# A change to a kernel

A Trainium2 kernel in Tile for eight cores. Each change is traced through the code before it is run; then its result is given, and at the end why.

## The inputs

From the reference program:

~~~python
kernel_name = 'mk_seq_preln_d1_jaxref_r4_f66671'
~~~

The reference program's inputs, by name, type and shape, before any split over the cores:

~~~text
L0_attn_x: bfloat16 [2, 2048, 256]
L0_attn_Wq: bfloat16 [256, 256]
L0_attn_bq: bfloat16 [256]
L0_attn_Wk: bfloat16 [256, 256]
L0_attn_bk: bfloat16 [256]
L0_attn_Wv: bfloat16 [256, 256]
L0_attn_bv: bfloat16 [256]
L0_attn_Wo: bfloat16 [256, 256]
L0_attn_bo: bfloat16 [256]
L0_ffn_w_gate: bfloat16 [704, 256]
L0_ffn_w_up: bfloat16 [704, 256]
L0_ffn_w_down: bfloat16 [256, 704]
~~~

## The kernel

This version passes the check below. Lines that stand in the diff are not repeated here, as marked.

~~~python
import math
import numpy as np
import ml_dtypes
import concourse.bass as bass
import concourse.tile as tile
from concourse import mybir
from concourse.libnrt import get_dma_mask_from_physical, logical_to_physical_core_id
BF = mybir.dt.bfloat16
F32 = mybir.dt.float32
I32 = mybir.dt.int32
I16 = mybir.dt.int16
OP = mybir.AluOpType
AF = mybir.ActivationFunctionType
AX = mybir.AxisListType
POOL = mybir.EngineType.Pool
T = 2048
D = 256
NB = 4
GROUP8 = [list(range(8))]
def input_shard_spec():
    return {
        "L0_attn_x": ("core_a", None, None),
        "L0_attn_Wq": (("core_b", "hbm"), None),
        "L0_attn_Wk": (("core_b", "hbm"), None),
        "L0_attn_Wv": (("core_b", "hbm"), None),
        "L0_attn_bq": (("core_b", "hbm"),),
        "L0_attn_bk": (("core_b", "hbm"),),
        "L0_attn_bv": (("core_b", "hbm"),),
        "L0_ffn_w_gate": (("core_a", "core_b", "hbm"), None),
        "L0_ffn_w_up": (("core_a", "core_b", "hbm"), None),
        "L0_ffn_w_down": (("core_a", "core_b", "hbm"), None),
    }
def _consts():
    bf = ml_dtypes.bfloat16
    ident = np.eye(128, dtype=np.float32)
    perm = np.zeros((128, 128), np.float32)
    fold = np.zeros((128, 128), np.float32)
    for h in range(4):
        for r in range(16):
            perm[h * 16 + r, 32 * h + r] = 1.0
            if r < 8:
                perm[h * 16 + r + 8, 32 * h + 16 + r] = -1.0
            else:
                perm[h * 16 + r - 8, 32 * h + 16 + r] = 1.0
            fold[32 * h + r, 32 * h + r] = 1.0
            fold[32 * h + 16 + r, 32 * h + r] = 1.0
    hb = np.zeros((128, 4), np.float32)
    for i in range(64):
        hb[i, i // 16] = 1.0 / 16
    e0 = np.zeros((128, 128), np.float32)
    e0[0] = 1.0
    kk, qq = np.meshgrid(np.arange(128), np.arange(128), indexing="ij")
    neg = np.where(kk > qq, -1e6, 0.0)
    zer = np.zeros((128, 128), np.float32)
    cb = np.concatenate([ident, perm, fold, e0, neg, zer, hb], axis=1).astype(bf)
    pos = np.arange(1, T + 1, dtype=np.float64)
    theta = 2500.0 ** (-2.0 * np.arange(8) / 16)
    rope = np.zeros((128, T), np.float64)
    for h in range(4):
        for r in range(16):
            rope[32 * h + r] = np.cos(pos * theta[r % 8])
            rope[32 * h + 16 + r] = np.sin(pos * theta[r % 8])
    g = -4 * 0.55 * np.sqrt(2 * np.log(pos)) / 3
    cf = np.zeros((128, 20), np.float32)
    cf[:, :16] = g.reshape(16, 128).T
    cf[16::32, 16] = 1.0
    cf[:, 17] = -0.5
# ... lines 68 to 75 stand in the diff
    cb_d = nc.inline_tensor(cb_np, name="cb")
    rope_d = nc.inline_tensor(rope_np, name="rope")
    cf_d = nc.inline_tensor(cf_np, name="cf")
    pid = nc.sync.partition_id()
    tok0 = (pid & 3) * 128
    with (
        tc.sbuf_pool(name="const", bufs=1) as cp,
        tc.sbuf_pool(name="work", bufs=2) as wp,
        tc.sbuf_pool(name="pp", bufs=6) as pp,
        tc.psum_pool(name="psS", bufs=2) as psS,
        tc.psum_pool(name="psO", bufs=1) as psO,
        tc.psum_pool(name="psM", bufs=3) as psM,
    ):
        cb = cp.tile([128, 772], BF, name="cb_s")
        rope = cp.tile([128, T], BF, name="rope_s")
        cf = cp.tile([128, 20], F32, name="cf_s")
        xt = [cp.tile([128, 4, D], BF, name=f"xt{j}") for j in range(NB)]
        xres = cp.tile([128, NB, D], BF, name="xres")
        wnat = cp.tile([64, 3, D], BF, name="wnat")
        brow = cp.tile([128, 128], BF, name="brow")
        bcol = cp.tile([64, 2], BF, name="bcol")
        bo_r = cp.tile([128, D], BF, name="bo_r")
        xrb = cp.tile([128, NB, D], F32, name="xrb")
        wo_n = cp.tile([128, 2, 256], BF, name="wo_n")
        wt = cp.tile([128, 688], BF, name="wt")
        ct = cp.tile([128, 16, 128], BF, name="ct")
        vx = [cp.tile([128, 4, 4, 32], BF, name=f"vx{j}") for j in range(NB)]
        qT = [[cp.tile([128, 512], BF, name=f"qT{j}{w}") for w in range(2)] for j in range(NB)]
        kT = [cp.tile([128, 512], BF, name=f"kT{j}") for j in range(NB)]
        yall = [cp.tile([128, D], BF, name=f"yall{j}") for j in range(NB)]
        oall = [cp.tile([128, 8, D], BF, name=f"oall{j}") for j in range(NB)]
        wall = cp.tile([128, 8, 608], BF, name="wall")
        piece = cp.tile([128, 608], BF, name="piece")
        ident = cb[:, 0:128]
        perm = cb[0:64, 128:256]
        fold = cb[:, 256:384]
        e0 = cb[:, 384:512]
        neg = cb[:, 512:640]
        zer = cb[:, 640:768]
        hb = cb[0:64, 768:772]
        nhalf = cf[:, 17:18]
        def xblk(j):
            return x[0, j * 512 : (j + 1) * 512, :].rearrange("(t p) f -> p t f", p=128)
        nc.vector.memset(brow[:], 0.0)
        nc.sync.dma_start(out=xt[0][:], in_=xblk(0))
        nc.scalar.dma_start(out=cb[:], in_=cb_d[:])
        for i, n in enumerate(("q", "k", "v")):
            nc.scalar.dma_start(out=wnat[:, i, :], in_=ins[f"L0_attn_W{n}"][:, :])
        nc.sync.dma_start(out=cf[:], in_=cf_d[:])
        for i, n in enumerate(("q", "k")):
            nc.sync.dma_start(
                out=bcol[:, i : i + 1], in_=ins[f"L0_attn_b{n}"][:].rearrange("(p o) -> p o", o=1)
            )
        nc.sync.dma_start(out=brow[0:1, 0:64], in_=ins["L0_attn_bv"][:].rearrange("(o p) -> o p", o=1))
        nc.sync.dma_start(out=brow[0:1, 64:128], in_=ins["L0_attn_bq"][:].rearrange("(o p) -> o p", o=1))
        nc.sync.dma_start(out=rope[:, 0:512], in_=rope_d[:, 0:512])
        nc.sync.dma_start(out=xt[1][:], in_=xblk(1))
        nc.sync.dma_start(out=rope[:, 512:T], in_=rope_d[:, 512:T])
        nc.sync.dma_start(out=xt[2][:], in_=xblk(2))
        nc.sync.dma_start(out=xt[3][:], in_=xblk(3))
        nc.gpsimd.memset(wt[64:128, 0:512], 0.0)
        nc.sync.dma_start(out=wt[0:88, 0:256], in_=ins["L0_ffn_w_gate"][:, :])
        nc.sync.dma_start(out=wt[0:88, 256:512], in_=ins["L0_ffn_w_up"][:, :])
        nc.sync.dma_start(
            out=wt[:, 512:688], in_=ins["L0_ffn_w_down"][:, :].rearrange("r (c k) -> (r c) k", c=4)
        )
        nc.sync.dma_start(
            out=wo_n[:], in_=ins["L0_attn_Wo"][:, :].rearrange("(a p) f -> p a f", p=128)
        )
        nc.sync.dma_start(
            out=bo_r[:], in_=ins["L0_attn_bo"][:].rearrange("(o p) -> o p", o=1).to_broadcast([128, D])
        )
        for j in range(NB):
            nc.sync.dma_start(out=xres[:, j, :], in_=x[0, bass.ds(tok0 + j * 512, 128), :])
        nc.gpsimd.memset(ct[:, 0:4, :], 0.0)
        for j in range(NB):
            nc.gpsimd.memset(vx[j][:], 1.0)
        nc.gpsimd.memset(ct[:, 4:16, :], 0.0)
        with tc.collective(
            replica_groups=GROUP8,
            shared_outs=[wall[:], *[t[:] for t in yall], *[t[:] for t in oall]],
            sems=1 + 2 * NB,
        ) as cc:
            wsem, ysem, osem = cc.sems[0], cc.sems[1 : 1 + NB], cc.sems[1 + NB :]
            obank = {}
            olist = {}
            pend = []
            def stats(src, n, tag):
# ... lines 164 to 171 stand in the diff
                nc.gpsimd.tensor_scalar(
                    out=ve[:], in0=mv[:, :, 1], scalar1=1e-5, scalar2=1.0, op0=OP.add, op1=OP.mult
                )
                rs = wp.tile([128, n], F32, name=f"rs{tag}")
                nc.gpsimd.tensor_tensor(out=rs[:], in0=ve[:], in1=nhalf.to_broadcast([128, n]), op=OP.pow)
# ... lines 177 to 183 stand in the diff
            wqk = cp.tile([128, 2, 2, 128], BF, name="wqk")
            wvq = cp.tile([128, 2, 128], BF, name="wvq")
            bext = cp.tile([128, 8], F32, name="bext")
            gk = cp.tile([128, 16, 4], F32, name="gk")
            def proj_weights():
# ... lines 189 to 195 stand in the diff
                nc.scalar.copy(out=wqk[:], in_=p1[:])
# ... lines 197 to 230 stand in the diff
                    op=OP.mult,
                )
            lnst = {}
            def ln_stats(j):
                lnst[j] = stats(xt[j], 4, "a")
                lnst[j] = (lnst[j], rstd(lnst[j], 4, "a"))
# ... lines 237 to 243 stand in the diff
                yield
                xT = wp.tile([128, 2, 512], BF, name="xT")
# ... lines 246 to 270 stand in the diff
                vdst = vx[j][:, :, :, 0:16]
                vsrc = pv[:, :, 0:64].rearrange("p t (h d) -> p t h d", h=4)
# ... lines 273 to 280 stand in the diff
                trs = {}
# ... lines 282 to 315 stand in the diff
            def scores(j, kt, p):
                q0 = max(0, (kt - 4 * j) * 128)
# ... lines 318 to 324 stand in the diff
                        skip_group_check=True,
# ... lines 326 to 332 stand in the diff
                pr = pp.tile([128, 2, 512], BF, name="p")
                nc.scalar.activation(out=pr[:, :, q0:512], in_=s[:, :, q0:512], func=AF.Exp, scale=0.25)
                return pr
            def av():
                j, kt, prs = pend.pop(0)
                q0 = max(0, (kt - 4 * j) * 128)
                last = kt == 4 * j + 3
                if kt == 0:
# ... lines 341 to 370 stand in the diff
                send_y(j, y)
                yield
            def targets(arm, ranks):
                res = []
                for r in ranks:
                    phys = logical_to_physical_core_id(arm.logical - arm.logical % 8 + r, arm.node_id_4)
                    res.append((phys % 8, get_dma_mask_from_physical(int(arm) % 128, phys)))
                return res
            def send_y(j, y):
                for arm in tc.SwitchCoreId([POOL], n=128):
                    me = arm.logical % 8
                    b, g = me // 4, me % 4
                    tr = []
                    for s, (pnc, _) in enumerate(targets(arm, [4 * b + s for s in range(4)])):
                        tr.append(
                            bass.RemoteDMATransfer(
                                dma_engine_mask=0xF << (4 * ((s - g) % 4)),
                                src=y[:, s, :],
                                dst=bass.Dst(
                                    yall[j][:, g * 64 : g * 64 + 64], rid=arm.pa.rid, pnc=pnc, write_sem=ysem[j].sem
                                ),
                            )
                        )
                    cc.remote_dma_fused(tr)
                cc.wait_inc(ysem[j], 16, acquire=[yall[j][:]])
            def send_o(j):
                ot = olist[j]
                for arm in tc.SwitchCoreId([POOL, mybir.EngineType.SP], n=128):
                    me = arm.logical % 8
                    ((pnc, mask),) = targets(arm, [0])
                    cc.remote_dma(
                        oall[j][:, me, :], ot[:], remote_sem=osem[j], pid=pnc, routing_id=arm.pa.rid,
                        dma_engine_mask=mask,
                    )
                    if me == 0:
                        total = 0
                        for r in range(8):
                            pr = logical_to_physical_core_id(arm.logical + r, arm.node_id_4)
                            total += bin(get_dma_mask_from_physical(pr, int(arm) % 128)).count("1")
                        cc.wait_inc(osem[j], total, acquire=[oall[j][:]])
                        for b in range(2):
                            nc.sync.dma_start(
                                out=out[b, j * 512 : j * 512 + 512, :].rearrange("(g p) f -> p g f", g=4),
                                in_=oall[j][:, 4 * b : 4 * b + 4, :],
                            )
# ... lines 416 to 478 stand in the diff
            def ffn_weights():
                wq = cp.tile([128, 688], BF, name="wq")
                yield from quant_exact(wt[:], 43, wq[:])
# ... lines 482 to 498 stand in the diff
                inc = cc.remote_dma_broadcast_einops(
                    wall[:], piece[:], remote_sem=wsem, repeat="R p f -> S p R f"
                )
                cc.wait_inc(wsem, inc, acquire=[wall[:]])
                yield
            woT = cp.tile([128, 2, D], BF, name="woT")
            def wo_prep():
# ... lines 506 to 513 stand in the diff
                yield
# ... lines 515 to 558 stand in the diff
                        gu.append(pg[:].rearrange("p r i -> p (r i)"))
                    if not act:
                        yield
# ... lines 562 to 648 stand in the diff
~~~

## The check

Each version is built for the chip and then run in the instruction-level simulator with its race detector on. The run must end, and the outputs must be finite and agree with the reference within bounds. A version can fail by a data race, a semaphore race, a deadlock, NaN or inf, wrong values, a read of memory that it has not written, or a refusal by the build. The simulator fills memory that was never written with NaN and refuses most reads of bytes that still belong to an earlier tile. Tile gives a tile its slot at its first write; tiles of one tag take their slots in the order in which the code first writes them, while other ready work may be reordered; a deadlock over slots is found when the kernel is built. The race detector takes semaphore waits and drains, with what follows from them, as order. Queue order serves between TensorE's matmuls and transposes, except in the row-tile case below; on another engine it does not order a compute instruction's write after an earlier compute instruction's read, whatever the distance. It also counts as data races, when nothing orders them, two engines on one PSUM bank and 32-partition quadrant, reads included; two matmuls from different row tiles of one tiling mode into one bank and quadrant; and two Pool instructions in which different Q7 cores both read or both write the same 16 partitions, the cores being counted from each operand's start partition. A wait on an engine's compute instruction covers its earlier compute instructions. Most reads of SBUF or PSUM bytes last written under another tensor's name are refused, padding included.

## Change 1, to the kernel above

~~~diff
--- before.py
+++ after.py
@@ -68,8 +68,37 @@
     for h in range(4):
         cf[32 * h : 32 * h + 32, 18 + h % 2] = 1.0
     return cb, rope.astype(bf), cf
+class _Counted:
+    def __init__(self, eng, kind):
+        self._eng, self._kind, self.ns = eng, kind, 0.0
+    def take(self):
+        ns, self.ns = self.ns, 0.0
+        return ns
+    def __getattr__(self, name):
+        fn = getattr(self._eng, name)
+        def call(*args, **kw):
+            o = kw.get("out", args[0] if args else None)
+            src = kw.get("in_", kw.get("in0", kw.get("rhs", o)))
+            n = src.free_size() if self._kind == "pe" else max(o.free_size(), src.free_size())
+            if self._kind == "pe":
+                self.ns += 0.55 * (128 if name == "transpose" else n) + 5
+            else:
+                fast = o.dtype == BF and (src.dtype == BF or name == "tensor_scalar")
+                rate = 1.05
+                if name in ("tensor_copy", "tensor_scalar", "tensor_single_scalar") and fast:
+                    rate = 0.6
+                elif name == "tensor_tensor" and fast:
+                    rate = 0.6
+                self.ns += 70 + rate * n
+            return fn(*args, **kw)
+        return call
+class _Thread:
+    def __init__(self, gen, ready=0.0):
+        self.gen, self.ready, self.done = gen, ready, False
 def kernel(tc, ins, outs):
     nc = tc.nc
+    V = _Counted(nc.vector, "dve")
+    PE = _Counted(nc.tensor, "pe")
     out = outs[0]
     x = ins["L0_attn_x"]
     cb_np, rope_np, cf_np = _consts()
@@ -164,8 +193,8 @@
                 st = wp.tile([128, n, 6], F32, name=f"st{tag}")
                 mv = wp.tile([128, n, 2], F32, name=f"mv{tag}")
                 for t in range(n):
-                    nc.vector.bn_stats(out=st[:, t, :], in_=src[:, t, :])
-                    nc.vector.bn_aggr(out=mv[:, t, :], in_=st[:, t, :])
+                    V.bn_stats(out=st[:, t, :], in_=src[:, t, :])
+                    V.bn_aggr(out=mv[:, t, :], in_=st[:, t, :])
                 return mv
             def rstd(mv, n, tag):
                 ve = wp.tile([128, n], F32, name=f"ve{tag}")
@@ -177,7 +206,7 @@
                 return rs
             def normed(src, mv, rs, n, xh):
                 for t in range(n):
-                    nc.vector.tensor_scalar(
+                    V.tensor_scalar(
                         out=xh[:, t, :], in0=src[:, t, :], scalar1=mv[:, t, 0:1], scalar2=rs[:, t : t + 1],
                         op0=OP.subtract, op1=OP.mult,
                     )
@@ -189,7 +218,7 @@
                 p1 = psM.tile([128, 2, 2, 128], F32, name="m")
                 for i in range(2):
                     for kt in range(2):
-                        nc.tensor.matmul(
+                        PE.matmul(
                             p1[:, i, kt, :], lhsT=wnat[:, i, kt * 128 : kt * 128 + 128], rhs=perm,
                             start=True, stop=True,
                         )
@@ -197,34 +226,34 @@
                 p2 = psM.tile([128, 2, 2, 64], F32, name="m")
                 for kt in range(2):
                     for w, i in ((0, 2), (1, 0)):
-                        nc.tensor.matmul(
+                        PE.matmul(
                             p2[:, kt, w, :], lhsT=wnat[:, i, kt * 128 : kt * 128 + 128],
                             rhs=ident[0:64, 0:64], start=True, stop=True,
                         )
                 nc.scalar.copy(out=wvq[:].rearrange("p k (w o) -> p k w o", w=2), in_=p2[:])
                 kl1 = wp.tile([64, 1], F32, name="kl1")
-                nc.vector.tensor_reduce(
+                V.tensor_reduce(
                     out=kl1[:], in_=wnat[:, 1, :], axis=AX.X, op=OP.add, apply_absolute_value=True
                 )
                 kab = wp.tile([64, 1], F32, name="kab")
-                nc.vector.tensor_reduce(
+                V.tensor_reduce(
                     out=kab[:], in_=bcol[:, 1:2], axis=AX.X, op=OP.max, apply_absolute_value=True
                 )
                 kv = wp.tile([64, 1], BF, name="kv")
-                nc.vector.scalar_tensor_tensor(
+                V.scalar_tensor_tensor(
                     out=kv[:], in0=kl1[:], scalar=1.2533 / 16, in1=kab[:], op0=OP.mult, op1=OP.add
                 )
                 p3 = psM.tile([128, 8], F32, name="m")
                 for i in range(2):
-                    nc.tensor.matmul(
+                    PE.matmul(
                         p3[:, i : i + 1], lhsT=perm, rhs=bcol[:, i : i + 1], start=True, stop=True
                     )
-                nc.tensor.matmul(
+                PE.matmul(
                     p3[:, 4:8], lhsT=kv[:, 0:1].to_broadcast([64, 128]), rhs=hb, start=True, stop=True
                 )
-                nc.vector.tensor_copy(out=bext[:, 0:2], in_=p3[:, 0:2])
-                nc.vector.tensor_copy(out=bext[:, 4:8], in_=p3[:, 4:8])
-                nc.vector.tensor_tensor(
+                V.tensor_copy(out=bext[:, 0:2], in_=p3[:, 0:2])
+                V.tensor_copy(out=bext[:, 4:8], in_=p3[:, 4:8])
+                V.tensor_tensor(
                     out=gk[:],
                     in0=cf[:, 0:16].unsqueeze(2).to_broadcast([128, 16, 4]),
                     in1=bext[:, 4:8].unsqueeze(1).to_broadcast([128, 16, 4]),
@@ -237,7 +266,7 @@
             def project(j, act):
                 if j not in lnst:
                     ln_stats(j)
-                    yield
+                    yield 1500
                 mv, rs = lnst[j]
                 xh = wp.tile([128, 4, D], BF, name="xh")
                 normed(xt[j], mv, rs, 4, xh)
@@ -246,25 +275,25 @@
                 pt = psM.tile([128, 2, 512], BF, name="m")
                 for t in range(4):
                     for kt in range(2):
-                        nc.tensor.transpose(
+                        PE.transpose(
                             pt[:, kt, t * 128 : t * 128 + 128], xh[:, t, kt * 128 : kt * 128 + 128], ident
                         )
                 if act:
                     nc.scalar.copy(out=xT[:, 0, :], in_=pt[:, 0, :])
-                    nc.vector.tensor_copy(out=xT[:, 1, :], in_=pt[:, 1, :])
+                    V.tensor_copy(out=xT[:, 1, :], in_=pt[:, 1, :])
                 else:
-                    nc.vector.tensor_copy(out=xT[:], in_=pt[:])
+                    V.tensor_copy(out=xT[:], in_=pt[:])
                 yield
                 pv = psM.tile([128, 4, 128], F32, name="m")
                 for t in range(4):
                     for kt in range(2):
-                        nc.tensor.matmul(
+                        PE.matmul(
                             pv[:, t, :], lhsT=xT[:, kt, t * 128 : t * 128 + 128], rhs=wvq[:, kt, :],
                             start=(kt == 0), stop=False,
                         )
-                    nc.tensor.matmul(pv[:, t, :], lhsT=e0, rhs=brow[:], start=False, stop=True)
+                    PE.matmul(pv[:, t, :], lhsT=e0, rhs=brow[:], start=False, stop=True)
                 qm = wp.tile([128, 4, 4], F32, name="qm")
-                nc.vector.tensor_reduce(
+                V.tensor_reduce(
                     out=qm[:], in_=pv[:, :, 64:128].rearrange("p t (h d) -> p t h d", h=4),
                     axis=AX.X, op=OP.max, apply_absolute_value=True,
                 )
@@ -273,8 +302,8 @@
                 if act:
                     nc.scalar.copy(out=vdst, in_=vsrc)
                 else:
-                    nc.vector.tensor_copy(out=vdst, in_=vsrc)
-                nc.vector.tensor_tensor(
+                    V.tensor_copy(out=vdst, in_=vsrc)
+                V.tensor_tensor(
                     out=ct[:, 4 * j : 4 * j + 4, 16::32], in0=qm[:], in1=gk[:, 4 * j : 4 * j + 4, :], op=OP.mult
                 )
                 yield
@@ -282,34 +311,34 @@
                 for i in (1, 0):
                     pq = psM.tile([128, 512], F32, name="m")
                     for kt in range(2):
-                        nc.tensor.matmul(
+                        PE.matmul(
                             pq[:], lhsT=wqk[:, i, kt, :], rhs=xT[:, kt, :], start=(kt == 0), stop=(kt == 1)
                         )
                     trs[i] = wp.tile([128, 512], BF, name=f"tr{i}")
-                    nc.vector.scalar_tensor_tensor(
+                    V.scalar_tensor_tensor(
                         out=trs[i][:], in0=pq[:], scalar=bext[:, i : i + 1],
                         in1=rope[:, j * 512 : j * 512 + 512], op0=OP.add, op1=OP.mult,
                     )
                     yield
                 pf = psM.tile([128, 512], F32, name="m")
-                nc.tensor.matmul(pf[:], lhsT=fold, rhs=trs[1][:], start=True, stop=True)
+                PE.matmul(pf[:], lhsT=fold, rhs=trs[1][:], start=True, stop=True)
                 if act:
                     nc.scalar.activation(out=kT[j][:], in_=pf[:], func=AF.Identity, bias=cf[:, 16:17])
                 else:
-                    nc.vector.tensor_scalar(
+                    V.tensor_scalar(
                         out=kT[j][:], in0=pf[:], scalar1=cf[:, 16:17], scalar2=None, op0=OP.add
                     )
                 if not act:
                     yield
                 pf = psM.tile([128, 512], F32, name="m")
-                nc.tensor.matmul(pf[:], lhsT=fold, rhs=trs[0][:], start=True, stop=False)
+                PE.matmul(pf[:], lhsT=fold, rhs=trs[0][:], start=True, stop=False)
                 for t in range(4):
-                    nc.tensor.matmul(
+                    PE.matmul(
                         pf[:, t * 128 : t * 128 + 128], lhsT=ct[:, 4 * j + t, :], rhs=ident,
                         start=False, stop=(t == 3),
                     )
                 for w in range(2):
-                    nc.vector.tensor_scalar(
+                    V.tensor_scalar(
                         out=qT[j][w][:], in0=pf[:], scalar1=cf[:, 18 + w : 19 + w], scalar2=None, op0=OP.mult
                     )
                 yield
@@ -318,7 +347,7 @@
                 s = psS.tile([128, 2, 512], F32, name="s")
                 for hh in range(2):
                     r = 64 * hh
-                    nc.tensor.matmul(
+                    PE.matmul(
                         s[:, hh, q0:512],
                         lhsT=kT[kt // 4][r : r + 64, (kt % 4) * 128 : (kt % 4) * 128 + 128],
                         rhs=qT[j][p][r : r + 64, q0:512], start=True, stop=(kt < 4 * j), tile_position=(r, 0),
@@ -326,7 +355,7 @@
                     )
                 if kt >= 4 * j:
                     for hh in range(2):
-                        nc.tensor.matmul(
+                        PE.matmul(
                             s[:, hh, q0 : q0 + 128], lhsT=ident, rhs=neg, start=False, stop=True,
                             skip_group_check=True,
                         )
@@ -341,30 +370,30 @@
                     obank[j] = psO.tile([128, 512], F32, name="o")
                 o = obank[j]
                 for h in range(4):
-                    nc.tensor.matmul(
+                    PE.matmul(
                         o[32 * h : 32 * h + 32, q0:512], lhsT=vx[kt // 4][:, kt % 4, h, :],
                         rhs=prs[h % 2][:, h // 2, q0:512], start=(kt == 0), stop=last,
                         tile_position=(0, 32 * h), skip_group_check=True,
                     )
                 if last:
-                    urgent.append(ynorm(j))
+                    urgent.append(_Thread(ynorm(j), clk["pe"] + 500))
             def ynorm(j):
                 o = obank[j]
                 oT = wp.tile([128, 512], BF, name="oT")
                 if j == NB - 1:
                     nc.scalar.copy(out=oT[:, 0:256], in_=o[:, 0:256])
-                    nc.vector.tensor_copy(out=oT[:, 256:512], in_=o[:, 256:512])
+                    V.tensor_copy(out=oT[:, 256:512], in_=o[:, 256:512])
                 else:
-                    nc.vector.tensor_copy(out=oT[:], in_=o[:])
+                    V.tensor_copy(out=oT[:], in_=o[:])
                 yield
                 po = psM.tile([128, 4, 128], BF, name="m")
                 for qt in range(4):
-                    nc.tensor.transpose(po[:, qt, :], oT[:, qt * 128 : qt * 128 + 128], ident)
+                    PE.transpose(po[:, qt, :], oT[:, qt * 128 : qt * 128 + 128], ident)
                 of = po[:].rearrange("p a (h d) -> p (a h) d", d=32)
                 rl = wp.tile([128, 16], F32, name="rl")
-                nc.vector.reciprocal(out=rl[:], in_=of[:, :, 16])
+                V.reciprocal(out=rl[:], in_=of[:, :, 16])
                 y = wp.tile([128, 4, 64], BF, name="y")
-                nc.vector.tensor_tensor(
+                V.tensor_tensor(
                     out=y[:].rearrange("p a (h d) -> p (a h) d", d=16), in0=of[:, :, 0:16],
                     in1=rl[:].unsqueeze(2).to_broadcast([128, 16, 16]), op=OP.mult,
                 )
@@ -416,63 +445,69 @@
             def quant_exact(src, nb, dst):
                 v = src.rearrange("p (n e) -> p n e", e=16)
                 am = wp.tile([128, nb], F32, name="wam")
-                nc.vector.tensor_reduce(out=am[:], in_=v, axis=AX.X, op=OP.max, apply_absolute_value=True)
+                V.tensor_reduce(out=am[:], in_=v, axis=AX.X, op=OP.max, apply_absolute_value=True)
                 sc = wp.tile([128, nb], F32, name="wsc")
-                nc.vector.tensor_scalar(
+                V.tensor_scalar(
                     out=sc[:], in0=am[:], scalar1=1.0 / 6, scalar2=1e-12, op0=OP.mult, op1=OP.max
                 )
                 inv = wp.tile([128, nb], F32, name="winv")
-                nc.vector.reciprocal(out=inv[:], in_=sc[:])
-                nc.vector.tensor_scalar(
+                V.reciprocal(out=inv[:], in_=sc[:])
+                V.tensor_scalar(
                     out=inv[:], in0=inv[:], scalar1=1.0 - 2.0**-22, scalar2=None, op0=OP.mult
                 )
                 xn = wp.tile([128, nb, 16], F32, name="wxn")
                 yield
-                nc.vector.tensor_tensor(
+                V.tensor_tensor(
                     out=xn[:], in0=v, in1=inv[:].unsqueeze(2).to_broadcast([128, nb, 16]), op=OP.mult
                 )
                 ex = wp.tile([128, nb, 16], F32, name="wex")
-                nc.vector.tensor_single_scalar(
+                V.tensor_single_scalar(
                     out=ex[:].bitcast(I32), in_=xn[:].bitcast(I32), scalar=0x7F800000, op=OP.bitwise_and
                 )
                 yield
-                nc.vector.tensor_scalar(
+                V.tensor_scalar(
                     out=ex[:], in0=ex[:], scalar1=1.0, scalar2=1.5 * 2.0**22, op0=OP.max, op1=OP.mult
                 )
-                nc.vector.tensor_tensor(out=xn[:], in0=xn[:], in1=ex[:], op=OP.add)
-                yield
-                nc.vector.tensor_tensor(out=xn[:], in0=xn[:], in1=ex[:], op=OP.subtract)
-                nc.vector.tensor_tensor(
+                V.tensor_tensor(out=xn[:], in0=xn[:], in1=ex[:], op=OP.add)
+                yield
+                V.tensor_tensor(out=xn[:], in0=xn[:], in1=ex[:], op=OP.subtract)
+                V.tensor_tensor(
                     out=dst.rearrange("p (n e) -> p n e", e=16), in0=xn[:],
                     in1=sc[:].unsqueeze(2).to_broadcast([128, nb, 16]), op=OP.mult,
                 )
             def quant(src, nb, dst, tag):
                 v = src.rearrange("p (n e) -> p n e", e=16)
                 am = wp.tile([128, nb], F32, name=f"am{tag}")
-                nc.vector.tensor_reduce(out=am[:], in_=v, axis=AX.X, op=OP.max, apply_absolute_value=True)
+                V.tensor_reduce(out=am[:], in_=v, axis=AX.X, op=OP.max, apply_absolute_value=True)
+                yield
                 sc = wp.tile([128, nb], BF, name=f"sc{tag}")
-                nc.vector.tensor_scalar(
+                V.tensor_scalar(
                     out=sc[:], in0=am[:], scalar1=1.0 / 6, scalar2=1e-12, op0=OP.mult, op1=OP.max
                 )
                 inv = wp.tile([128, nb], BF, name=f"inv{tag}")
+                yield
                 with nc.allow_low_precision(reason="the block scale multiplies bf16 data"):
-                    nc.vector.reciprocal(out=inv[:], in_=sc[:])
+                    V.reciprocal(out=inv[:], in_=sc[:])
+                yield
                 xn = wp.tile([128, nb, 16], BF, name=f"xn{tag}")
-                nc.vector.tensor_tensor(
+                V.tensor_tensor(
                     out=xn[:], in0=v, in1=inv[:].unsqueeze(2).to_broadcast([128, nb, 16]), op=OP.mult
                 )
+                yield
                 ex = wp.tile([128, nb, 16], BF, name=f"ex{tag}")
-                if nb > 16:
-                    yield
-                nc.vector.tensor_single_scalar(
+                V.tensor_single_scalar(
                     out=ex[:].bitcast(I16), in_=xn[:].bitcast(I16), scalar=0x7F80, op=OP.bitwise_and
                 )
-                nc.vector.tensor_scalar(
+                yield
+                V.tensor_scalar(
                     out=ex[:], in0=ex[:], scalar1=1.0, scalar2=96.0, op0=OP.max, op1=OP.mult
                 )
-                nc.vector.tensor_tensor(out=xn[:], in0=xn[:], in1=ex[:], op=OP.add)
-                nc.vector.tensor_tensor(out=xn[:], in0=xn[:], in1=ex[:], op=OP.subtract)
-                nc.vector.tensor_tensor(
+                yield
+                V.tensor_tensor(out=xn[:], in0=xn[:], in1=ex[:], op=OP.add)
+                yield
+                V.tensor_tensor(out=xn[:], in0=xn[:], in1=ex[:], op=OP.subtract)
+                yield
+                V.tensor_tensor(
                     out=dst.rearrange("p (n e) -> p n e", e=16), in0=xn[:],
                     in1=sc[:].unsqueeze(2).to_broadcast([128, nb, 16]), op=OP.mult,
                 )
@@ -482,17 +517,17 @@
                 yield
                 pt = psM.tile([128, 4, 128], BF, name="m")
                 for i in range(4):
-                    nc.tensor.transpose(pt[:, i, 0:88], wq[0:88, i * 128 : i * 128 + 128], ident[0:88, 0:88])
-                nc.vector.tensor_copy(
+                    PE.transpose(pt[:, i, 0:88], wq[0:88, i * 128 : i * 128 + 128], ident[0:88, 0:88])
+                V.tensor_copy(
                     out=piece[:, 0:352].rearrange("p (i o) -> p i o", i=4), in_=pt[:, :, 0:88]
                 )
                 yield
                 pd = psM.tile([128, 2, 128], BF, name="m")
                 for hf in range(2):
-                    nc.tensor.transpose(pd[0:88, hf, :], wq[:, 512 + hf * 88 : 600 + hf * 88], ident)
+                    PE.transpose(pd[0:88, hf, :], wq[:, 512 + hf * 88 : 600 + hf * 88], ident)
                 nc.gpsimd.memset(piece[64:128, 352:608], 0.0)
                 for hf in range(2):
-                    nc.vector.tensor_copy(
+                    V.tensor_copy(
                         out=piece[0:88, 352 + hf * 128 : 480 + hf * 128].rearrange("p (c r) -> p c r", c=4),
                         in_=pd[0:88, hf, :].rearrange("p (r c) -> p c r", c=4),
                     )
@@ -506,8 +541,8 @@
                 po = psM.tile([128, 2, 2, 128], BF, name="m")
                 for kt in range(2):
                     for a in range(2):
-                        nc.tensor.transpose(po[:, kt, a, :], wo_n[:, a, kt * 128 : kt * 128 + 128], ident)
-                nc.vector.tensor_copy(out=woT[:].rearrange("p k (a o) -> p k a o", a=2), in_=po[:])
+                        PE.transpose(po[:, kt, a, :], wo_n[:, a, kt * 128 : kt * 128 + 128], ident)
+                V.tensor_copy(out=woT[:].rearrange("p k (a o) -> p k a o", a=2), in_=po[:])
                 nc.gpsimd.tensor_tensor(
                     out=xrb[:], in0=xres[:], in1=bo_r[:].unsqueeze(1).to_broadcast([128, NB, D]), op=OP.add
                 )
@@ -515,44 +550,47 @@
             def evac2(dst, src, both):
                 if both:
                     nc.scalar.copy(out=dst[:, 0, :], in_=src[:, 0, :])
-                    nc.vector.tensor_copy(out=dst[:, 1, :], in_=src[:, 1, :])
+                    V.tensor_copy(out=dst[:, 1, :], in_=src[:, 1, :])
                 else:
-                    nc.vector.tensor_copy(out=dst[:], in_=src[:])
+                    V.tensor_copy(out=dst[:], in_=src[:])
             def ffn(j):
                 act = j == NB - 1
                 py = psM.tile([128, 2, 128], BF, name="m")
                 for kt in range(2):
-                    nc.tensor.transpose(py[:, kt, :], yall[j][:, kt * 128 : kt * 128 + 128], ident)
+                    PE.transpose(py[:, kt, :], yall[j][:, kt * 128 : kt * 128 + 128], ident)
                 yT = wp.tile([128, 2, 128], BF, name="yT")
                 evac2(yT, py, act)
                 yield
                 po = psM.tile([128, D], F32, name="m")
                 for kt in range(2):
-                    nc.tensor.matmul(po[:], lhsT=yT[:, kt, :], rhs=woT[:, kt, :], start=(kt == 0), stop=(kt == 1))
+                    PE.matmul(po[:], lhsT=yT[:, kt, :], rhs=woT[:, kt, :], start=(kt == 0), stop=(kt == 1))
                 x1 = wp.tile([128, 1, D], F32, name="x1")
-                nc.vector.tensor_tensor(out=x1[:, 0, :], in0=po[:], in1=xrb[:, j, :], op=OP.add)
+                V.tensor_tensor(out=x1[:, 0, :], in0=po[:], in1=xrb[:, j, :], op=OP.add)
                 x2 = wp.tile([128, 1, D], BF, name="x2")
                 mv = stats(x1, 1, "b")
                 rs = rstd(mv, 1, "b")
-                yield
+                yield 1000
                 normed(x1, mv, rs, 1, x2)
                 x2q = wp.tile([128, D], BF, name="x2q")
                 yield from quant(x2[:, 0, :], 16, x2q[:], "x")
                 yield
                 pt = psM.tile([128, 2, 128], BF, name="m")
                 for kt in range(2):
-                    nc.tensor.transpose(pt[:, kt, :], x2q[:, kt * 128 : kt * 128 + 128], ident)
+                    PE.transpose(pt[:, kt, :], x2q[:, kt * 128 : kt * 128 + 128], ident)
                 x2T = wp.tile([128, 2, 128], BF, name="x2T")
                 evac2(x2T, pt, act)
                 yield
                 h = wp.tile([128, 704], BF, name="h")
+                while "gu" in held:
+                    yield 300
+                held.add("gu")
                 for hf in range(2):
                     gu = []
                     for w in range(2):
                         pg = psM.tile([128, 4, 88], F32, name="m")
                         for kt in range(2):
                             o0 = w * 176 + kt * 88
-                            nc.tensor.matmul(
+                            PE.matmul(
                                 pg[:], lhsT=x2T[:, kt, :], rhs=wall[:, 4 * hf : 4 * hf + 4, o0 : o0 + 88],
                                 start=(kt == 0), stop=(kt == 1),
                             )
@@ -562,87 +600,111 @@
                     th = wp.tile([128, 352], F32, name="th")
                     nc.scalar.activation(out=th[:], in_=gu[0], func=AF.Tanh, scale=0.5)
                     u1 = wp.tile([128, 352], F32, name="u1")
-                    nc.vector.scalar_tensor_tensor(
+                    V.scalar_tensor_tensor(
                         out=u1[:], in0=th[:], scalar=1.0, in1=gu[1], op0=OP.add, op1=OP.mult
                     )
-                    nc.vector.scalar_tensor_tensor(
+                    V.scalar_tensor_tensor(
                         out=h[:, hf * 352 : hf * 352 + 352], in0=u1[:], scalar=0.5, in1=gu[0],
                         op0=OP.mult, op1=OP.mult,
                     )
                     if not act:
                         yield
+                held.discard("gu")
                 hq = wp.tile([128, 704], BF, name="hq")
                 yield from quant(h[:], 44, hq[:], "h")
                 yield
                 ph = psM.tile([128, 8, 128], BF, name="m")
                 for r in range(8):
-                    nc.tensor.transpose(ph[0:88, r, :], hq[:, r * 88 : r * 88 + 88], ident)
+                    PE.transpose(ph[0:88, r, :], hq[:, r * 88 : r * 88 + 88], ident)
                 hT = wp.tile([88, 8, 128], BF, name="hT")
                 if act:
                     nc.scalar.copy(out=hT[:, 0:3, :], in_=ph[0:88, 0:3, :])
-                    nc.vector.tensor_copy(out=hT[:, 3:8, :], in_=ph[0:88, 3:8, :])
+                    V.tensor_copy(out=hT[:, 3:8, :], in_=ph[0:88, 3:8, :])
                 else:
-                    nc.vector.tensor_copy(out=hT[:], in_=ph[0:88, :, :])
+                    V.tensor_copy(out=hT[:], in_=ph[0:88, :, :])
                 yield
                 pd = psM.tile([128, 8, 32], F32, name="m")
                 for t in range(8):
                     c, hf = t // 2, t % 2
                     o0 = 352 + hf * 128 + c * 32
-                    nc.tensor.matmul(
+                    PE.matmul(
                         pd[:], lhsT=hT[:, t, :], rhs=wall[0:88, :, o0 : o0 + 32], start=(t == 0), stop=(t == 7)
                     )
                 ot = wp.tile([128, D], BF, name=f"ot{j}")
-                nc.vector.tensor_tensor(
+                V.tensor_tensor(
                     out=ot[:], in0=x1[:, 0, :], in1=pd[:].rearrange("p r o -> p (r o)"), op=OP.add
                 )
                 olist[j] = ot
                 send_o(j)
                 yield
+            clk = {"act": 0.0, "act0": 0.0, "pe": 0.0, "dve": 0.0}
+            held = set()
             urgent = []
             queue = []
-            def step():
+            def step(force=False):
                 for lst in (urgent, queue):
-                    while lst:
+                    for th in sorted(lst, key=lambda t: t.ready) if force else lst:
+                        if not force and (th.ready > clk["pe"] or clk["dve"] > clk["pe"] + 700):
+                            continue
+                        V.take(), PE.take()
                         try:
-                            next(lst[0])
-                            return
+                            extra = next(th.gen) or 0
                         except StopIteration:
-                            lst.pop(0)
-            def drain():
-                while urgent or queue:
-                    step()
-            def attention(j, slots):
-                n, used = 2 * (4 * j + 4), 0
+                            lst.remove(th)
+                            return True
+                        pe, dve = PE.take(), V.take()
+                        clk["pe"] = max(clk["pe"], th.ready) + pe + (200 if pe else 0)
+                        if dve:
+                            clk["dve"] = max(clk["dve"], th.ready, clk["pe"] + 250 if pe else 0) + dve
+                        th.ready = max(th.ready, clk["dve"], clk["pe"] + 250 if pe else 0) + 130 + extra
+                        return True
+                return False
+            def drain(lst):
+                while any(th in lst for th in urgent + queue):
+                    step(True)
+            def start(gen):
+                th = _Thread(gen, clk["pe"])
+                queue.append(th)
+                return th
+            def attention(j):
                 for kt in range(4 * j + 4):
                     prs = []
                     for p in range(2):
+                        PE.take()
                         prs.append(scores(j, kt, p))
+                        q0 = max(0, (kt - 4 * j) * 128)
+                        clk["pe"] = max(clk["pe"], clk["act0"]) + 400
+                        clk["act0"] = clk["act"]
+                        clk["act"] = max(clk["act"], clk["pe"] + 250) + 51 + 0.833 * 2 * (512 - q0)
                         if p == 1:
                             if pend:
                                 av()
+                                clk["pe"] += 400
                             pend.append((j, kt, prs))
-                        i = 2 * kt + p + 1
-                        while used < slots * i // n:
-                            step()
-                            used += 1
+                        while clk["pe"] < clk["act0"] and step():
+                            pass
             with tc.manual_schedule():
                 proj_weights()
                 ln_stats(0)
                 for _ in project(0, True):
                     pass
-                queue.append(project(1, True))
-                attention(0, 9)
-                drain()
-                queue.extend([project(2, False), ffn_weights(), wo_prep()])
-                attention(1, 20)
-                drain()
-                queue.extend([project(3, False), ffn(0)])
-                attention(2, 24)
-                drain()
-                queue.extend([ffn(1), ffn(2)])
-                attention(3, 30)
-                drain()
+                p1 = start(project(1, True))
+                w = [start(ffn_weights()), start(wo_prep())]
+                attention(0)
+                drain([p1])
+                p2 = start(project(2, False))
+                queue.insert(0, queue.pop())
+                attention(1)
+                drain([p2])
+                p3 = start(project(3, False))
+                queue.insert(0, queue.pop())
+                f0 = start(ffn(0))
+                attention(2)
+                drain([p3])
+                drain([f0])
+                f1 = start(ffn(1))
+                f2 = start(ffn(2))
+                attention(3)
                 av()
-                drain()
-                queue.append(ffn(3))
-                drain()
+                drain(urgent + [f0, f1, f2])
+                drain([start(ffn(3))])
~~~

### Trace

1. Hunks in order.
 - `_Counted` and `_Thread` are added. `V` and `PE` wrap `nc.vector` and `nc.tensor` and accumulate an estimated time.
 - `nc.vector`/`nc.tensor` become `V`/`PE` throughout the body of the collective, with operands unchanged.
 - `project` yields 1500, and `ffn` yields 1000 after `rstd`.
 - `av` wraps `ynorm(j)` in a thread with `clk["pe"] + 500`.
 - `quant` gains yields between its instructions.
 - `ffn` takes a `held` "gu" lock around the `pg` tiles (psM tag "m", 3 banks).
 - `step` picks any ready thread by estimated clocks. `drain(lst)` waits for named threads only.
 - The driver starts `w` early and runs `f1`, `f2` side by side during `attention(3)`.

2. Wrapper. Does `__getattr__` change an operand? `return fn(*args, **kw)` forwards everything. `o` comes from `out` or the first argument, and `src` from `in_`, `in0` or `rhs`. Transposes with three positional arguments fall back to `o`, which has a size. No instruction is altered.

3. PSUM tag "m". `pg` for w=0 stays live over yields until `th` and `h` have read it. Two `ffn` threads each holding two of three slots would block each other. `while "gu" in held: yield 300` keeps the second out, and `held.discard("gu")` follows the last reader. Other threads write and evacuate their "m" tile inside one step, so one slot stays free. A waiter gains at least 430 ns of `ready` per turn, so a forced step eventually picks the holder. This closes.

4. Work tags, bufs=2. Do more than two live tiles share a tag? `project` threads are drained one before the next. `f0` is drained before `f1` and `f2`, and `f3` starts after both. At most two `ffn` threads share `x1`, `h`, `hq` and the quant tags. Parts of `wo_prep` are left out. On the printed lines this closes.

5. `w` is never drained by name. Could `f0` read `woT` or `wall` early? `ffn_weights` has about seven steps, and both `w` threads compete from `attention(0)` on. `project(1)` and `project(2)` together take about seventeen steps, and a forced step picks the lowest `ready`, which alternates the threads. Completion before `f0` is likely, but the exact `wo_prep` steps are left out. No verdict rests here.

6. `yall[j]`. The only writers are the remote transfers of `send_y(j, y)`, followed locally by `cc.wait_inc(ysem[j], 16, acquire=[yall[j][:]])`. That code is reached in `ynorm(j)` after its first yield. `ffn(j)` opens with `PE.transpose(py[:, kt, :], yall[j][...], ident)` and holds no test that `ynorm(j)` has run.
 - j=0: `ynorm(0)` is created at kt=0 of `attention(1)`, a whole phase before `f0` starts. `urgent` is scanned first, so it is finished.
 - j=1: it is created at kt=0 of `attention(2)`, again a phase before `f1`.
 - j=2: `attention(2)` leaves its last block in `pend`. `ynorm(2)` is created only by `av()` at kt=0, p=1 of `attention(3)`, while `f2 = start(ffn(2))` is queued before that. In the old queue `ffn(1)` had to end before `ffn(2)` began. That order is gone.

7. Question: do the clocks still place `f2`'s first step after `send_y(2)`? Take X = `clk["pe"]` when `f1` and `f2` start, so both have `ready` X. If `f0` ends in the drain, its `ot` step leaves dve near X+589, and act lies behind. If it ends inside the attention, the tail scores leave act near X+114 and act0 near X-286. Both give the same first numbers.
 - kt=0, p=0: pe = X+400, act0 at most X+114, act = X+650+904 = X+1554. No step is taken, since pe is above act0.
 - kt=0, p=1: pe = X+800, act0 = X+1554, act = X+2458. `av()` appends `ynorm(2)` with ready X+1300, then pe = X+1200.
 - Step: `ynorm(2)` is not ready. `f1` runs two transposes (151+200), so pe = X+1551. Its copy of 256 costs 224, so dve = X+1801+224 = X+2024 and its ready = X+2154.
 - 1551 < 1554, so another step: `ynorm(2)` copies fp32 `o`, 70+538 = 608, giving dve = X+2632 and ready X+2762. It stops at its first yield, before `send_y`.
 - Next step: dve exceeds pe+700 = X+2251, so nothing runs.
 - kt=1, p=0: pe = X+1954, act0 = X+2458. The gate is X+2654 against dve X+2632, so it is open. `ynorm(2)` (2762) and `f1` (2154) are not ready. `f2` has ready X, so it runs.
So `f2`'s transposes of `yall[2]` are emitted here, ahead of the second step of `ynorm(2)` that holds `send_y(2)`.

8. How thin is that? The gate passes by about 22 ns of estimated time, so a differing `free_size` convention could move it. But the clocks are computed in Python from shapes, so the emission order is fixed at build, and the printed costs give the early read. If leftover `w` threads were queued, they could shift it.

9. Does anything repair the order? The driver is under `tc.manual_schedule()`, so the order written is the order issued. Dependency tracking sees a read before the write, so it can make no read-after-write wait. The only wait on `ysem[2]` for this buffer comes later. `yall[2]` is a `const` tile with no memset, named only in `shared_outs`. Every core issues the read before it issues its own part of `send_y(2)`, so the bytes read have not been written by any sender that follows the same program. The Trainium skill's 00-overview page says engines synchronise only through semaphores, and none stands before this read.

10. Later `f3` starts after `drain(urgent + ...)`. That list is evaluated after the last `av()`, so it includes `ynorm(3)`, and the read of `yall[3]` is ordered.

11. Weighing. Slots and the "gu" lock close, and `w` is likely in time. The fault is `ffn(2)` reading `yall[2]` ahead of the exchange that fills it. The first sign expected is a read of never-written memory. A race against the remote writes that land later is the second possibility, and NaN carried onwards the third.

Verdict before the run: it reads memory that it has not written, or goes out of bounds (chance of passing: 14 in 100).

### Result

The version produced NaN or inf.

~~~text
concourse.bass_interp.WorkerFailure: Worker process crashed during simulation: 2 (exit code 1), 3 (exit code 1), 5 (exit code 1), 8 (exit code 1)
Worker 2 raised bass_rust.NonfiniteError: m_1502 has 32768 nan elements, 100%
(The other workers' errors are in this exception's `raised`, and on stderr.)
~~~

## Trying a fix

Step 7 found it: `f2` transposes unfilled `yall[2]`. 32768 = 128·2·128 fits `py` behind `m_1502`; the cut message names no buffer. `ffn(j)` must follow `send_y(j, y)`. The same lost order also threatens `wall` and `woT` (undrained `w`) and the one-slot `o`.

~~~diff
--- before.py
+++ after.py
@@ -368,4 +368,5 @@
                 last = kt == 4 * j + 3
                 if kt == 0:
+                    drain(urgent)
                     obank[j] = psO.tile([128, 512], F32, name="o")
                 o = obank[j]
@@ -399,4 +400,5 @@
                 )
                 send_y(j, y)
+                sent.add(j)
                 yield
             def targets(arm, ranks):
@@ -556,4 +558,6 @@
             def ffn(j):
                 act = j == NB - 1
+                while j not in sent:
+                    yield 300
                 py = psM.tile([128, 2, 128], BF, name="m")
                 for kt in range(2):
@@ -640,4 +644,5 @@
             clk = {"act": 0.0, "act0": 0.0, "pe": 0.0, "dve": 0.0}
             held = set()
+            sent = set()
             urgent = []
             queue = []
@@ -696,5 +701,5 @@
                 queue.insert(0, queue.pop())
                 attention(1)
-                drain([p2])
+                drain([p2] + w)
                 p3 = start(project(3, False))
                 queue.insert(0, queue.pop())
~~~

`ffn(j)` now emits nothing before its `send_y`, so its read follows the declared wait. Each poll adds at least 430 to `ready`, and forced steps serve `urgent` first, so polling ends. `ynorm` uses one of three "m" slots while "gu" holds at most two. The remaining risk is the changed emission order around left-out lines, or a second fault behind the NaN; both look modest. Chance of passing: 84 in 100.

The patched version passed the check.

The run confirms that the patch as a whole passes; it was not run on a chip. The `sent` test cures the fault. `drain(urgent)` adds order that no run tested alone, and gives up overlap of `ynorm` with later scores. "threatens `wall` and `woT`" is false for both. A forced step of `drain([p1])` emits `wo_prep` at the latest. By the printed clocks `ffn_weights` has taken two steps when `attention(0)` ends, and the forced steps alternate it with the six that `project(1)` has left, so its broadcast and `cc.wait_inc(wsem, ...)` are emitted, and both threads of `w` end, inside `drain([p1])`. The added `+ w` therefore changes nothing here; it only makes explicit an order that the clocks already give. No further place to mend shows.

## Why change 1 failed

The deciding rule is a settled fact about eight cores: `cc.wait_inc`, as called here, only declares the count, and `acquire=` holds only this core's later accesses. Before the change, `step()` served `urgent` first and ran `ffn(2)` only after `ffn(1)` had ended. That queue order alone kept the read behind `send_y(2)`; `ffn` itself tested nothing.

On a chip this is harm too, not run: the emitted order is the same, so the transposes would read whatever the buffer held and the output block would be wrong.

The trace in hindsight. The cause was found, but the named first sign was not what occurred. Steps 6 and 7 decided it, and their clock figures recount.

Step 11's forecast failed: "The first sign expected is a read of never-written memory"; the message is a `NonfiniteError`, which the step ranked third.

Step 9 is false: "named only in `shared_outs`"; `yall[j]` also stands in the `dst` and `acquire` of `send_y` and in the transposes of `ffn`, as step 6 itself states. Its conclusion that the bytes read "have not been written by any sender that follows the same program" does not follow either: a peer that runs ahead may already have passed its own read and sent, so only this core's own columns are sure to be unwritten.

Steps 4 and 5 are false where they say that parts or steps of `wo_prep` are left out: its lines 506 to 513 stand in the diff, and it is a single step up to its only `yield`. Its thread keeps ready 0 until it runs, and by the printed clocks `project(1)` still has steps left after `attention(0)`, so the first forced step of `drain([p1])` takes `wo_prep` at the latest. That excludes an early read of `woT` by `ffn(0)`. `pg`, the first tile computed from `wall`, has 128 × 4 × 88 = 45056 elements, not the count in the message.

To carry over. When a fixed queue order is replaced by a choice among ready threads, check for each buffer filled by peers that the step declaring the wait is emitted before its reader, by a test in the reader or by a drain, since `cc.wait_inc` does not hold a read emitted before it.
